# A change to a kernel

A Trainium2 kernel in raw Bass. Each change is traced through the code before it is run; then its result is given, and at the end why.

## The inputs

From the reference program:

~~~python
kernel_name = 'mk_perceiver_d2_seqx_r4_d91a01'
~~~

The reference program's inputs, by name, type and shape:

~~~text
x: float32 [2, 64, 256]
ctx_2048: float32 [2, 1024, 512]
L0_xattn_Wq: float32 [256, 1024]
L0_xattn_Wkv: float32 [512, 2048]
L0_xattn_null_kv: float32 [2, 64]
L0_xattn_Wout: float32 [1024, 256]
L0_xattn_ln_scale: float32 [256]
L0_xattn_ln_bias: float32 [256]
L0_attn_Wq: float32 [256, 256]
L0_attn_Wk: float32 [256, 256]
L0_attn_Wv: float32 [256, 256]
L0_attn_Wo: float32 [256, 256]
L0_attn_bo: float32 [256]
L0_attn_ln_g: float32 [256]
L0_attn_ln_b: float32 [256]
L0_attn_q_gamma: float32 [64]
L0_attn_k_gamma: float32 [64]
L0_ffn_gate_w1: float32 [256, 256]
L0_ffn_gate_b1: float32 [256]
L0_ffn_gate_w2: float32 [8, 256]
L0_ffn_gate_b2: float32 [8]
L0_ffn_W1: float32 [1024, 256]
L0_ffn_b1: float32 [1024]
L0_ffn_W2: float32 [256, 1024]
L0_ffn_b2: float32 [256]
L0_ffn_TW1: float32 [8, 1024, 256]
L0_ffn_Tb1: float32 [8, 1024]
L0_ffn_TW2: float32 [8, 256, 1024]
L0_ffn_Tb2: float32 [8, 256]
L1_xattn_w_qkv: float32 [768, 256]
L1_xattn_w_proj: float32 [256, 256]
L1_xattn_b_proj: float32 [256]
L1_attn_norm_w: float32 [256]
L1_attn_in_w: float32 [1288, 256]
L1_attn_conv_w: float32 [768, 4]
L1_attn_conv_b: float32 [768]
L1_attn_dt_bias: float32 [8]
L1_attn_A_log: float32 [8]
L1_attn_D_param: float32 [8]
L1_attn_gnorm_w: float32 [512]
L1_attn_out_w: float32 [256, 512]
L1_attn_scorer_w1: float32 [64, 256]
L1_attn_scorer_w2: float32 [1, 64]
L1_attn_summ_w: float32 [64, 256]
L1_attn_q_w: float32 [64, 256]
L1_attn_k_w: float32 [64, 64]
L1_attn_v_w: float32 [256, 64]
L1_attn_gate_w: float32 [256, 512]
L1_ffn_W1: float32 [8, 256, 1024]
L1_ffn_b1: float32 [8, 1024]
L1_ffn_W2: float32 [8, 1024, 256]
L1_ffn_b2: float32 [8, 256]
L1_ffn_Wr: float32 [256, 8]
L1_ffn_br: float32 [8]
~~~

## The kernel

This version passes the check below. Parts that the changes do not touch are left out, as marked.

~~~python
from contextlib import ExitStack
import concourse.bass as bass
import numpy as np
from concourse import mybir
ALU = mybir.AluOpType
ACT = mybir.ActivationFunctionType
F32 = mybir.dt.float32
F32R = mybir.dt.float32r
AX_X = mybir.AxisListType.X
P = 128
B, NQ, DIM = 2, 64, 256
TOK = B * NQ
NCTX, CTX = 1024, 512
KT = DIM // P
CT = CTX // P
KEYT = NCTX // P
H0, DH0 = 16, 64
INNER = H0 * DH0
PAIRS = H0 // 2
# ... lines 20 to 29 left out
XM = [(part, hf, k) for hf in range(2) for part in range(2) for k in range(KT)]
XM_BANK = (1, 7, 2, 3, 6, 0, 1, 7)
XM_AT = [[XM.index((part, hf, k)) for hf, k in QUARTERS] for part in range(2)]
GIVEN_MOE = 7
UNIT = 2048
TERMS = ((0, 0), (0, 1), (1, 0))
UNITS = (["wq", "wk0", "wk1", "wv0", "wv1", "wout", "att", "f1b"] + [f"f1e{e}" for e in range(E)]
         + ["f2b"] + [f"f2e{e}" for e in range(E)] + ["xat", "mb1", "mb2", "mb3"]
         + [f"m1e{e}" for e in range(E)] + [f"m2e{e}" for e in range(E)])
SPLIT = [u for u in UNITS if u[:3] in ("f1e", "f2b", "f2e", "m1e", "m2e")]
RELEASE = {u: n + 1 for n, u in enumerate([u for u in UNITS if u not in SPLIT])}
HALF, SLOTS = UNIT // 2, 4
# ... lines 42 to 51 left out
def slot_free(p):
    if p < SLOTS:
        return "units_used", RELEASE["wout" if p < 2 else "att"]
# ... lines 55 to 67 left out
NR, NA, NB, NC = 4, 5, 3, 4
CONST = {}
COLS = {}
VECS = {}
def _lay(table, items):
    at = 0
    for name, n in items:
        table[name] = (at, at + n)
        at += n
    return at
# ... lines 78 to 80 left out
NCOLS = _lay(COLS, [("gate_b1", KT), ("conv_w", CHT * TAPS), ("conv_b", CHT), ("nk", 1), ("gw2", KT * E),
                    ("wr", KT * E), ("D", DIN // P), ("gnorm_w", DIN // P)])
NVECS = _lay(VECS, [("ln_scale", DIM), ("ln_bias", DIM), ("ln_g", DIM), ("ln_b", DIM), ("bo", DIM),
                    ("qk_gamma", 2 * DH0), ("gate_b2", E), ("nv", DH0), ("b_proj", DIM), ("norm_w", DIM),
                    ("dt_bias", NH), ("A_log", NH), ("sw2", SD), ("br", E)])
BIAS1, BIAS2 = (0, F), (F, F + DIM)
NROWS = F + DIM
N_RSQRT, RSQRT_QK, RSQRT_PAIR = 9, 3, 6
ROWT = B * PAIRS
GROUPS = ROWT // 2
# ... lines 91 to 97 stand in the diff
        need = []
        before = last.get(place)
        if before in SPLIT:
            need += [lo_done(half_of(before, n)) for n in range(2)]
        count = max(RELEASE.get(before, 0), RELEASE.get(after, 0))
        if count:
# ... lines 104 to 111 stand in the diff
    for n, unit in enumerate(units[:freed]):
        place = cycle[n % len(cycle)]
        put(unit, place, after="wout" if n < len(cycle) else None)
    for n in range(NC):
        put(units[freed + n], NR + NA + NB + n, after="xat")
    for n, unit in enumerate(units[freed + NC:]):
        put(unit, cycle[(freed + n) % len(cycle)])
    return plan
PLAN = plan_places()
PLACE = {unit: place for unit, place, _ in PLAN}
LANDED = {unit: 16 * sum(1 for _, q, _ in PLAN[:n + 1] if q == place) for n, (unit, place, _) in enumerate(PLAN)}
# ... lines 123 to 126 left out
def cut(base, at, *free):
    n = 1
    for f in free:
        n *= f
    ap = base[:, at:at + n]
    if len(free) == 1:
        return ap
    axes = "abcd"[:len(free)]
    return ap.rearrange(f"p ({' '.join(axes)}) -> p {' '.join(axes)}", **dict(zip(axes, free)))
ONCE = {
    "tensor_made": [
        "null_ps", "out0_ps", "qkT_ps", "simA_ps", "ptA_ps", "outA_ps", "gh_ps", "g_ps",
# ... lines 139 to 145 left out
    "vector_made": [
        "null_sb", "nv_ready", "qk_ready", "simA_max", "probsA", "hm_ready", "rsel_ready", "o1_ready", "xbc_sbV",
# ... lines 148 to 150 left out
def perceiver_kernel(nc, x_in, ctx_in, ctxT_in, units_in, const_in, cols_in, vecs_in, rows_in, gate_in, out):
    with ExitStack() as stack:
        def sb(name, *free):
            return stack.enter_context(nc.sbuf_tensor(name, [P, *free], F32))
        names = {}
        def ev(name):
            if name not in names:
                names[name] = stack.enter_context(nc.semaphore(name))
            return names[name]
        ticked = {kind: [] for kind in ONCE}
        def made(name):
            kind = next(k for k, results in ONCE.items() if name in results)
            return ev(kind), ONCE[kind].index(name) + 1
        def tick(name):
            kind = next(k for k, results in ONCE.items() if name in results)
            ticked[kind].append(name)
            assert ticked[kind] == ONCE[kind][:len(ticked[kind])], "ONCE is not in the program's order"
            return ev(kind), 1
        with ExitStack() as pairs:
            def pair(name, *free):
                return [pairs.enter_context(nc.sbuf_tensor(name + half, [P, *free], F32R)) for half in ("_hi", "_lo")]
            CXT = pair("ctx_turned", CT, NCTX)
            CXN = pair("ctx_split", KEYT, CTX)
            QP = pair("q_keys", CT, PAIRS, P)
            PT = pair("probs_turned", KEYT, 2 * P)
        ctxmem = sb("ctxmem", 8 * UNIT)
        ctxT = cut(ctxmem, 0, B, KT, NCTX)
        ctxN = cut(ctxmem, B * KT * NCTX, B, KEYT, DIM)
        arena = sb("arena", NA * UNIT)
        with ExitStack() as pairs:
            acts = pairs.enter_context(nc.sbuf_tensor("acts", [P, 3 * UNIT], F32R))
        scr = sb("scr", 3 * UNIT)
# ... lines 183 to 185 left out
        fixed = sb("fixed", NR * UNIT)
        pbuf = sb("pbuf", 4 * 1152)
        work = sb("work", PAIRS * TOK)
        const = sb("const", NCONST)
        cols = sb("cols", NCOLS)
# ... lines 191 to 195 left out
        xT = sb("xT", KT, TOK)
# ... lines 197 to 200 left out
        def p_(name):
            return cols[:, COLS[name][0]:COLS[name][1]]
        def v_(name):
            return vecs[:, VECS[name][0]:VECS[name][1]]
        def unit(name):
            n = PLACE[name]
            if n < NR:
                return fixed[:, n * UNIT:(n + 1) * UNIT]
            if n < NR + NA:
                return arena[:, (n - NR) * UNIT:(n - NR + 1) * UNIT]
            n = (n - NR - NA + NC) % (NB + NC)
            return ctxmem[:, n * UNIT:(n + 1) * UNIT]
        ident = c_("ident")
        cw = p_("conv_w").rearrange("p (t k) -> p t k", t=CHT)
        W = [stack.enter_context(nc.psum_tensor(f"W{n}", [P, 1024], F32)) for n in range(4)]
        def bank(n):
            return W[n // 2][:, 512 * (n % 2):512 * (n % 2) + 512]
# ... lines 218 to 222 left out
        stat = cut(small, 16, ROWT, 2)
        null_s = cut(small, 48, B * PAIRS)
        negm = cut(small, 64, B * PAIRS)
        rinv0, w_null = cut(small, 80, ROWT), cut(small, 96, ROWT)
# ... lines 227 to 231 left out
        selfmax = cut(small, 176, B * PAIRS)
        z1 = cut(small, 192, B * PAIRS, 2)
        z1s, rinv1 = cut(small, 224, B * PAIRS), cut(small, 240, B * PAIRS)
# ... lines 235 to 240 left out
        rmax, rsel, rneg, rz, gate = (cut(small, 304 + n, 1) for n in range(5))
        top = scr[:, UNIT:]
        op = [cut(top, 1024 * n, CT, 4, NQ) for n in range(2)]
        oT0 = cut(top, 2048, PAIRS, TOK)
# ... lines 245 to 251 stand in the diff
        QK, QKT, PA = cut(scr, 0, 512), cut(scr, 512, 4, TOK), cut(scr, 1024, HA, TOK)
        SA, PTA, SQ = cut(scr, 1536, HA, NQ), cut(scr, 1792, HA, TOK), cut(scr, 2304, 512)
        XS = [cut(acts, UNIT * n, E, KT, TOK) for n in range(2)]
        UTS = [cut(acts, 2 * UNIT + F * n, FT, TOK) for n in range(2)]
        HNS = [cut(acts, 2 * UNIT + F + DIM * n, DIM) for n in range(2)]
        DM = cut(acts, 2 * UNIT, E * TOK)
        U = cut(work, 0, F)
        HG, HM, GT = cut(pbuf, 0, KT, TOK), cut(pbuf, 256, KT, B * E), cut(pbuf, 304, TOK)
        MASKT = cut(pbuf, 0, TOK)
        def w_slot(part, p):
            n = p % SLOTS
            return WH[:, n, :] if part == 0 else (WL01[:, n, :] if n < 2 else WL23[:, n - 2, :])
        def half_in(p):
            return unit(SPLIT[p // 2])[:, (p % 2) * HALF:(p % 2 + 1) * HALF]
        QZ = cut(scr, 0, 2, B, 8, NQ)
        PT1 = [cut(scr, 2048 + 1152 * n, 9, TOK) for n in range(2)]
        SELF, K1 = cut(scr, 4352, B, PAIRS, NQ), cut(scr, 5888, 2, TOK)
        PV = cut(ctxmem, (NB + NC) * UNIT, ROWT, P)
        RSEL, RB, OT1 = cut(work, 0, ROWT, 32), cut(work, 512, KT, TOK), cut(work, 768, KT, TOK)
        probs1 = cut(pbuf, 0, 4, 1152)
        XP, C1 = cut(scr, 0, CHT, B, PAD), cut(scr, 832, CHT, TOK)
        XC, TH = cut(scr, 1600, CHT, TOK), cut(scr, 2368, CHT * TOK)
        ZS, ZT, ZW = cut(scr, 3136, DIN), cut(scr, 3648, DIN), cut(scr, 4160, DIN)
        DTX, Y2, GM = cut(scr, 4672, DIN), cut(scr, 5184, DIN), cut(scr, 5696, TOK)
        DX = cut(scr, 0, DIN)
        EX, MT = cut(pbuf, 0, NH, TOK), cut(pbuf, 1024, NH, TOK)
        YA, YGT, YSQ = cut(pbuf, 2048, DIN), cut(pbuf, 2560, 4, TOK), cut(scr, 3648, DIN)
        PQ, KM, VM = cut(pbuf, 3072, 2, TOK), cut(pbuf, 3328, TOK), cut(pbuf, 3456, DIM)
        SCB, SCT, CMP, CMP2, KEEP, KEEPS = (cut(pbuf, 3712 + P * n, P) for n in range(6))
        LG, PEN, PM, PMT = (cut(work, P * n, P) for n in range(4))
        RET, RETT = cut(work, 512, DIM), cut(work, 768, KT, TOK)
        GTH, G1 = cut(scr, 832, DIM), cut(scr, 1088, DIM)
        uses67 = []
        for g in range(GROUPS):
# ... lines 286 to 303 stand in the diff
        @block.sync
        def _(sync):
            sync.dma_start(x[:, :], x_in).then_inc(ev("x_in"), 16)
            first = CONST["ones"][0]
            sync.dma_start(const[:, 0:first], const_in[:, 0:first]).then_inc(ev("const_in"), 16)
            def load(n):
                name, place, waits = PLAN[n]
# ... lines 311 to 318 stand in the diff
                load(n)
                if PLAN[n][0] == "f2e0":
                    for b in range(B):
                        sync.dma_start(ctxT[:, b], ctxT_in[b, 0:DIM].rearrange("(c p) k -> p c k", p=P))\
                            .then_inc(ev("ctxT_in"), 16)
                        sync.dma_start(ctxN[:, b], ctx_in[b, :, DIM:].rearrange("(t p) c -> p t c", p=P))\
# ... lines 325 to 327 left out
                    sync.dma_start(bias_rows[0:E, :], rows_in[E + 1:2 * E + 1, :]).then_inc(ev("rows2_in"), 16)
            sync.wait_ge(ev("y_used"), 2 * (E + 1))
            sync.dma_start(out, x[:, :]).then_inc(ev("stored"), 16)
            sync.wait_ge(ev("stored"), 16)
# ... lines 332 to 343 stand in the diff
                    pool.wait_ge(ev(f"place{PLACE[u]}"), LANDED[u])
                    pool.wait_ge(ev(slot_free(p)[0]), slot_free(p)[1])
                    pool.tensor_copy(w_slot(0, p), half_in(p)).then_inc(ev(hi_done(p)[0]), 1)
                else:
                    pool.wait_ge(ev(hi_done(p)[0]), hi_done(p)[1])
                    pool.tensor_tensor(w_slot(1, p), half_in(p), f32(w_slot(0, p)), ALU.subtract)\
                        .then_inc(ev(lo_done(p)[0]), 1)
            pool.wait_ge(ev("const_in"), 16)
            for n in range(N_RSQRT):
                pool.wait_ge(ev("var_ready"), n + 1)
                src, dst, wide = {RSQRT_QK: (ssq, rqk, 8), RSQRT_PAIR: (ve2, rstd2, 2)}.get(n, (ve, rstd, 1))
# ... lines 355 to 364 stand in the diff
                            pool.dma_start(gatew, gate_in).then_inc(ev("gatew_in"), 16)
                if n == 1:
                    pool.memset(PA, 0.0).then_inc(ev("pa_zero"), 1)
                if n == RSQRT_QK:
# ... lines 369 to 390 left out
        def _(act):
            turned = [0]
            def keep_xT(ps):
                turned[0] += 1
                act.wait_ge(ev("xT_ps"), turned[0])
                act.copy(xT[:, :, :], ps[:, 0:DIM].rearrange("p (k t) -> p k t", k=KT)).then_inc(ev("xT_sb"), 1)
            def keep_w_hi(u, halves=(0, 1)):
                for p in [half_of(u, n) for n in halves]:
                    act.wait_ge(ev(f"place{PLACE[u]}"), LANDED[u])
                    act.wait_ge(ev(slot_free(p)[0]), slot_free(p)[1])
                    act.copy(w_slot(0, p), half_in(p)).then_inc(ev(hi_done(p)[0]), 1)
            def hidden(n, func):
# ... lines 403 to 408 left out
                    act.activation(U[:, hf * 512:(hf + 1) * 512], bank(4 + hf), func).then_inc(ev("u_ready"), 1)
                for hf in range(2):
                    act.wait_ge(ev("uT_ps"), 2 * n + hf + 1)
                    act.copy(UTS[0][:, 4 * hf:4 * hf + 4, :], bank(6 + hf).rearrange("p (t m) -> p t m", t=4))\
# ... lines 413 to 422 stand in the diff
                    act.wait_ge(ev("sim_done"), TURN)
# ... lines 424 to 437 stand in the diff
                    act.copy(PT[0][:, 4 * c:4 * c + 4, (r % 2) * P:(r % 2 + 1) * P],
                             bank(4 + c).rearrange("p (t m) -> p t m", t=4)).then_inc(ev("ph_sb"), 1)
            def keep_op(g):
                for c in range(CT):
                    act.wait_ge(ev("op_ps"), CT * g + c + 1)
                    if g >= 2 and c == 0:
                        act.wait_ge(ev("oT_ps"), g - 1)
                    act.copy(op[g % 2][:, c], bank67("op_sb", CT * g + c)[:, 0:2 * P].rearrange("p (h q) -> p h q", h=4))\
                        .then_inc(ev("op_sb"), 1)
            def softmax0(r):
                for n in SPLIT_AT.get(r, ()):
                    keep_hi(n)
# ... lines 450 to 452 left out
                act.activation(probs0[:, r % 2, :], W[r % 2][:, :], ACT.Exp, bias=negm[:, r:r + 1],
                               accum_out=stat[:, r, 1:2]).then_inc(ev("exp_done"), 1)
                act.activation(stat[:, r, 0:1], null_s[:, r:r + 1], ACT.Exp, bias=negm[:, r:r + 1])\
# ... lines 456 to 476 stand in the diff
            act.activation(SQ, bank(2), ACT.Square).then_inc(*tick("sq_ready"))
            act.wait_ge(ev("qkv_ps"), 2)
            act.copy(vsb[:, :], bank(3)[:, 0:DIM]).then_inc(ev("v_sb"), 1)
            act.wait_ge(*made("qkT_ps"))
            act.copy(QKT, bank(4).rearrange("p (t m) -> p t m", t=4)).then_inc(*tick("qkT_sb"))
            keep_w_hi("f1e0", [1])
            act.wait_ge(*made("simA_max"))
            act.activation(SA, SA, ACT.Exp, scale=DH0 ** -0.5).then_inc(*tick("simA_exp"))
            act.wait_ge(*made("ptA_ps"))
            act.copy(PTA, bank(7).rearrange("p (t m) -> p t m", t=4)).then_inc(*tick("ptA_sb"))
# ... lines 487 to 490 left out
            act.wait_ge(ev("cols_in"), 16)
            for o in range(KT):
                act.activation(HG[:, o, :], bank(1)[:, o * P:(o + 1) * P], ACT.Relu, bias=p_("gate_b1")[:, o:o + 1])\
# ... lines 494 to 496 left out
            for e in range(E):
                for b in range(B):
                    act.mul(XS[0][:, e, :, b * NQ:(b + 1) * NQ], xT[:, :, b * NQ:(b + 1) * NQ], gmix[:, b, e:e + 1])\
# ... lines 500 to 502 left out
                if e == 2:
                    act.wait_ge(ev("gT_ps"), 1)
                    act.copy(GT[0:E + 1, :], bank(3)[0:E + 1, 0:TOK]).then_inc(*tick("gT_sb"))
# ... lines 506 to 512 left out
            act.copy(K1, bank(7)[:, 0:DIM].rearrange("p (i t) -> p i t", i=KT)).then_inc(*tick("k1_sb"))
            act.wait_ge(*made("v1_ps"))
            act.copy(vsb[:, :], bank(6)[:, 0:DIM]).then_inc(ev("v_sb"), 1)
            act.wait_ge(ev("pads_zero"), 4)
            for r in range(ROWT + 2):
                if r >= 2:
                    q = r - 2
                    for n, (t, bk) in enumerate(((0, 4), (6, 7))):
# ... lines 521 to 523 left out
                        act.copy(PT1[q % 2][:, t:t + 3, :], bank(bk)[:, 0:3 * P].rearrange("p (t m) -> p t m", t=3))\
                            .then_inc(ev("pt1_sbA"), 1)
                if r < ROWT:
                    b, j = r % 2, r // 2
                    m = b * PAIRS + j
# ... lines 529 to 531 left out
                    act.activation(probs1[:, r % 4, 0:NCTX], W[r % 2][:, :], ACT.Exp, bias=negm[:, m:m + 1],
# ... lines 533 to 536 left out
            act.copy(RB, bank(1)[:, 0:DIM].rearrange("p (i t) -> p i t", i=KT)).then_inc(*tick("rb_sb"))
# ... lines 538 to 540 left out
            act.copy(XP[:, 4:6, :, TAPS - 1:], bank(3)[:, 0:2 * TOK].rearrange("p (t b q) -> p t b q", t=2, b=B))\
# ... lines 542 to 546 left out
            for t in range(CHT):
                act.activation(C1[:, t, :].rearrange("p (b q) -> p b q", b=B), XP[:, t, :, TAPS - 1:], ACT.Identity,
                               bias=p_("conv_b")[:, t:t + 1], scale=cw[:, t, TAPS - 1:TAPS]).then_inc(ev("tap3"), 1)
# ... lines 550 to 556 left out
            act.copy(cums, bank(5)[:, 0:NH]).then_inc(*tick("cums"))
            act.wait_ge(*made("cums"))
            for h in range(NH):
                ex = act.activation(EX[:, h, :], W[1][:, h * TOK:(h + 1) * TOK], ACT.Exp, bias=cums[:, h:h + 1])
            ex.then_inc(*tick("ex_ready"))
            act.wait_ge(*made("G_ps"))
            act.mul(GM, bank(6)[:, 0:TOK], 0.25).then_inc(*tick("gm_ready"))
# ... lines 564 to 567 left out
            act.copy(PQ[0:SD], bank(2)[0:SD, 0:2 * TOK].rearrange("p (n t) -> p n t", n=2)).then_inc(*tick("pq_sb"))
# ... lines 569 to 571 left out
            act.copy(KM[0:SD, :], bank(3)[0:SD, 0:TOK]).then_inc(*tick("km_sb"))
            act.wait_ge(*made("vm_ps"))
            act.copy(VM, bank(4)[:, 0:DIM]).then_inc(*tick("vm_sb"))
# ... lines 575 to 577 left out
            act.copy(PMT, bank(0)[:, 0:P]).then_inc(*tick("pmT_sb"))
            act.wait_ge(*made("retT_ps"))
            act.copy(RETT, bank(3)[:, 0:DIM].rearrange("p (k t) -> p k t", k=KT)).then_inc(*tick("retT_sb"))
# ... lines 581 to 584 left out
            act.copy(HNS[0], hn[:, :]).then_inc(*tick("hn_hi"))
# ... lines 586 to 588 left out
            act.copy(MASKT[0:E, :], bank(0)[0:E, 0:TOK]).then_inc(*tick("maskT_sb"))
            for n, (hf, k) in enumerate(QUARTERS):
                act.wait_ge(ev("xm_ps"), XM_AT[0][n] + 1)
                act.copy(XS[0][:, 4 * hf:4 * hf + 4, k, :], bank(XM_BANK[XM_AT[0][n]]).rearrange("p (e t) -> p e t", e=4))\
# ... lines 593 to 600 left out
        def _(dve):
# ... lines 602 to 614 left out
            def moments(src):
                step(dve.bn_stats(st6, src))
                step(dve.bn_aggr(mv, st6))
            def norm(src, dst, eps):
                moments(src)
                rsqrt(dve.tensor_scalar(ve, mv[:, 1:2], eps, None, ALU.add))
                return dve.tensor_scalar(dst, src, mv[:, 0:1], rstd, ALU.subtract, ALU.mult)
# ... lines 622 to 624 left out
            def keep_w_lo(u, halves=(0, 1)):
                for p in [half_of(u, n) for n in halves]:
                    if lo_maker(p) == "vector":
                        dve.wait_ge(ev(hi_done(p)[0]), hi_done(p)[1])
                        dve.tensor_tensor(w_slot(1, p), half_in(p), f32(w_slot(0, p)), ALU.subtract)\
                            .then_inc(ev(lo_done(p)[0]), 1)
            def use_hidden(n):
                for hf in range(2):
# ... lines 633 to 659 stand in the diff
                    at = (slice(None), slice(4 * c, 4 * c + 4), slice((r % 2) * P, (r % 2 + 1) * P))
                    dve.tensor_tensor(PT[1][at], bank(4 + c).rearrange("p (t m) -> p t m", t=4), f32(PT[0][at]),
                                      ALU.subtract).then_inc(ev("pl_sb"), 1)
            def keep_heads(g):
# ... lines 664 to 667 left out
            def softmax0(r):
                dve.wait_ge(ev("sim_done"), r + 1)
                step(dve.tensor_reduce(mx[:, r % 2:r % 2 + 1], W[r % 2][:, :], AX_X, ALU.max))
                dve.tensor_scalar(negm[:, r:r + 1], mx[:, r % 2:r % 2 + 1], null_s[:, r:r + 1], -1.0, ALU.max, ALU.mult)\
                    .then_inc(ev("negm_ready"), 1)
                for n in SPLIT_AT.get(r, ()):
                    keep_lo(n)
# ... lines 675 to 678 left out
            def null_probs(g):
                dve.wait_ge(ev("rinv_ready"), 2 * g + 2)
                step(dve.tensor_tensor(w_null[:, 2 * g:2 * g + 2], stat[:, 2 * g:2 * g + 2, 0], rinv0[:, 2 * g:2 * g + 2],
                                       ALU.mult))
                if g >= 2:
# ... lines 684 to 702 stand in the diff
                    dve.wait_ge(ev("vecs_in"), 16)
                    dve.tensor_tensor(NVL, bc(v_("nv"), 1, 2), bc(c_("headof"), 2, DH0), ALU.mult).then_inc(*tick("nv_ready"))
                    step(dve.tensor_tensor(x[:, :], x[:, :], v_("ln_bias"), ALU.add))
                if r % 2 == 1:
                    null_probs(r // 2)
                if r % 2 == 0 and r >= 4:
# ... lines 709 to 714 stand in the diff
            rsqrt(dve.tensor_scalar(ve, mv[:, 1:2], 1e-6, None, ALU.add),
                  lambda: dve.scalar_tensor_tensor(out=xn[:, :], in0=bank(0)[:, 0:DIM], scalar=mv[:, 0:1], in1=v_("ln_scale"),
                                                   op0=ALU.subtract, op1=ALU.mult))
            step(dve.scalar_tensor_tensor(out=x[:, :], in0=xn[:, :], scalar=rstd, in1=x[:, :], op0=ALU.mult, op1=ALU.add))
            moments(x[:, :])
            rsqrt(twice_normed(ve, 1e-5),
                  lambda: dve.scalar_tensor_tensor(out=xn[:, :], in0=x[:, :], scalar=mv[:, 0:1], in1=v_("ln_g"),
                                                   op0=ALU.subtract, op1=ALU.mult))
# ... lines 723 to 727 left out
            rsqrt(dve.tensor_scalar(ssq, ssq, 1.0 / DH0, 1e-16, ALU.mult, ALU.max),
# ... lines 729 to 731 left out
            dve.tensor_tensor(qk8, qk8, bc(rqk, 2, DH0), ALU.mult).then_inc(*tick("qk_ready"))
            dve.wait_ge(*made("simA_ps"))
            sa4 = SA.rearrange("p (i m) q -> p i m q", m=2)
            for b in range(B):
                for m in range(2):
                    ins = dve.tensor_copy(sa4[b * NQ:(b + 1) * NQ, :, m, :],
                                          bank(5 + m)[b * NQ:(b + 1) * NQ, 0:2 * TOK]
# ... lines 739 to 741 left out
            dve.tensor_tensor(SA, SA, bc(smax, 2, NQ), ALU.subtract).then_inc(*tick("simA_max"))
# ... lines 743 to 756 left out
            dve.wait_ge(ev("cols_in"), 16)
            dve.tensor_tensor(HM.rearrange("p k (b e) -> p k b e", b=B),
                              bc(p_("gw2").rearrange("p (k e) -> p k e", k=KT), 2, B), bc(hmean, 3, E), ALU.mult)\
# ... lines 760 to 769 left out
            for e in range(E):
                for b in range(B):
                    dve.wait_ge(ev("xh_ready"), B * e + b + 1)
                    dve.scalar_tensor_tensor(out=XS[1][:, e, :, b * NQ:(b + 1) * NQ], in0=xT[:, :, b * NQ:(b + 1) * NQ],
                                             scalar=gmix[:, b, e:e + 1], in1=f32(XS[0][:, e, :, b * NQ:(b + 1) * NQ]),
                                             op0=ALU.mult, op1=ALU.subtract).then_inc(ev("xl_ready"), 1)
# ... lines 776 to 792 left out
            for i in range(2):
                for b in range(B):
                    dve.tensor_tensor(QZ[:, i, b], bc(bank(5)[:, i * TOK + b * NQ:i * TOK + (b + 1) * NQ], 1, 8),
                                      bc(c_("hmask"), 2, NQ), ALU.mult).then_inc(ev("qz_ready"), 1)
            for r in range(ROWT + 4):
# ... lines 798 to 801 left out
                if r < ROWT:
                    m = (r % 2) * PAIRS + r // 2
                    dve.wait_ge(ev("sim1_done"), r + 1)
                    step(dve.tensor_reduce(mx[:, r % 2:r % 2 + 1], W[r % 2][:, :], AX_X, ALU.max))
                    if r < B:
                        dve.wait_ge(ev("self_ps"), r + 1)
                        dve.tensor_copy(SELF[:, r], bank((4, 7)[r]).rearrange("p (j q) -> p j q", j=PAIRS))\
                            .then_inc(ev("self_sb"), 1)
                        dve.wait_ge(ev("self_sb"), r + 1)
                        step(dve.tensor_reduce(selfmax[:, r * PAIRS:(r + 1) * PAIRS], SELF[:, r], AX_X, ALU.max))
                    dve.tensor_scalar(negm[:, m:m + 1], mx[:, r % 2:r % 2 + 1], selfmax[:, m:m + 1], -1.0, ALU.max, ALU.mult)\
                        .then_inc(ev("negm1_ready"), 1)
                if 2 <= r < ROWT + 2:
# ... lines 815 to 820 left out
                if r == ROWT:
                    dve.wait_ge(ev("exp1_done"), ROWT)
                    step(dve.tensor_tensor(z1s, z1[:, :, 0], z1[:, :, 1], ALU.add))
                    step(dve.reciprocal(rinv1, z1s))
                    dve.tensor_tensor(RSEL, bc(rinv1, 2, 32), bc(c_("ownhead"), 1, ROWT), ALU.mult)\
# ... lines 826 to 834 left out
            rsqrt(twice_normed(ve2[:, 1:2], 1e-5),
                  lambda: dve.scalar_tensor_tensor(out=xn[:, :], in0=x[:, :], scalar=mv[:, 0:1], in1=v_("norm_w"),
                                                   op0=ALU.subtract, op1=ALU.mult))
# ... lines 838 to 878 left out
            step(dve.scalar_tensor_tensor(out=DX.rearrange(t4, t=4), in0=XC[:, 0:4, :], scalar=0.5, in1=bc(p_("D"), 2, TOK),
                                          op0=ALU.mult, op1=ALU.mult))
            step(dve.scalar_tensor_tensor(out=ZW.rearrange(t4, t=4), in0=ZS.rearrange(t4, t=4), scalar=0.5,
                                          in1=bc(p_("gnorm_w"), 2, TOK), op0=ALU.mult, op1=ALU.mult))
# ... lines 883 to 932 left out
            dve.tensor_tensor(HNS[1], hn[:, :], f32(HNS[0]), ALU.subtract).then_inc(*tick("hn_lo"))
# ... lines 934 to 940 left out
            for hf in range(2):
                dve.tensor_tensor(DM.rearrange("p (e t) -> p e t", e=E)[:, 4 * hf:4 * hf + 4], bc(ident, 1, 4),
                                  bc(mask[:, 4 * hf:4 * hf + 4], 2, TOK), ALU.mult).then_inc(ev("dm_ready"), 1)
            dve.tensor_scalar(rneg, rmax, -1.0, None, ALU.mult).then_inc(*tick("rneg"))
            for n, (hf, k) in enumerate(QUARTERS):
# ... lines 946 to 969 left out
        def _(pe):
            turned, taken = [0], [0]
            def need(u):
                pe.wait_ge(ev(f"place{PLACE[u]}"), LANDED[u])
            def stay_warm(n, times):
                for _ in range(times):
                    pe.matmul(bank(n)[:, 0:P], ident, ident, start=True, stop=True)
# ... lines 977 to 980 left out
            def turn_x(dst, src, let_go=False):
                taken[0] += 1
                pe.wait_ge(ev("xn_ready"), taken[0])
                mm = pe.transpose(dst[:, 0:P], src[:, 0:P], ident)
                if let_go:
                    mm.then_inc(ev("units_used"), 1)
                kept_turned(pe.transpose(dst[:, P:2 * P], src[:, P:2 * P], ident))
# ... lines 988 to 1019 stand in the diff
                    for c in range(CT):
                        if j == 0 and kh == 0:
                            pe.wait_ge(ev("ctx_lo"), 8 * b + c + 1)
                        for n, (a, z) in enumerate(TERMS):
# ... lines 1024 to 1035 stand in the diff
                        mm = pe.transpose(bank(4 + c)[:, t * P:(t + 1) * P],
                                          probs0[:, r % 2, (4 * c + t) * P:(4 * c + t + 1) * P], ident)
                    mm.then_inc(ev("pt_ps"), 1)
            def free67(kind, n):
                at = uses67.index((kind, n))
                if at >= 2:
                    before, m = uses67[at - 2]
                    pe.wait_ge(ev(before), m + 1)
                return bank67(kind, n)
            def attend(g):
                pe.wait_ge(ev("pl_sb"), 4 * (g + 1))
                if g % (GROUPS // B) == 0:
                    pe.wait_ge(ev("ctx_lo"), 8 if g == 0 else CHUNKS)
                for c in range(CT):
                    ps = free67("op_sb", CT * g + c)[:, 0:2 * P]
                    for t in range(KEYT):
# ... lines 1052 to 1059 stand in the diff
                    need("wv0")
                    need("wv1")
                    pe.wait_ge(*made("nv_ready"))
                ps = free67("oT_sb", g)
# ... lines 1064 to 1066 left out
                pe.wait_ge(ev("op_sb"), CT * (g + 1))
                for jj in range(2):
                    for c in range(CT):
                        wv = unit("wv0" if c < 2 else "wv1").rearrange("p (c n) -> p c n", c=2)
                        for hh in range(2):
                            h = 4 * (g % (GROUPS // B)) + 2 * jj + hh
                            mm = pe.matmul(ps[hh * DH0:(hh + 1) * DH0, jj * NQ:(jj + 1) * NQ],
                                           wv[:, c % 2, h * DH0:(h + 1) * DH0], op[g % 2][:, c, 2 * jj + hh, :],
                                           start=False, stop=(c == CT - 1), skip_group_check=True)
# ... lines 1076 to 1100 stand in the diff
                    project_heads(r // 2 - 2)
                if r >= 1:
                    turn_probs(r - 1)
            need("wout")
            wo = unit("wout").rearrange("p (j n) -> p j n", j=PAIRS)
            def project_out(pairs):
                for j in pairs:
                    mm = pe.matmul(bank(0)[:, 0:DIM], oT0[:, j, :], wo[:, j, :], start=(j == 0), stop=(j == PAIRS - 1))
                    if j == PAIRS - 2:
                        mm.then_inc(ev("units_used"), 1)
                return mm
            pe.wait_ge(ev("oT_sb"), GROUPS - 1)
            pe.wait_ge(ev("exp_done"), ROWT)
            project_out(range(PAIRS - 2))
# ... lines 1115 to 1117 left out
            project_out(range(PAIRS - 2, PAIRS)).then_inc(*tick("out0_ps"))
            stay_warm(3, 17)
            turn_x(bank(1), xn, let_go=True)
            need("att")
            wa = unit("att")[:, 0:KT * 768].rearrange("p (k n) -> p k n", k=KT)
            wo = unit("att")[:, KT * 768:].rearrange("p (k n) -> p k n", k=KT)
            for lo, hi in ((0, 512), (512, 768)):
                for k in range(KT):
                    mm = pe.matmul(W[1][:, lo:hi], xT[:, k, :], wa[:, k, lo:hi], start=(k == 0), stop=(k == KT - 1))
                mm.then_inc(ev("qkv_ps"), 1)
            stay_warm(6, 14)
# ... lines 1129 to 1133 left out
            for h in range(HA):
                o = DH0 * (h % 2)
                mm = pe.matmul(bank(5 + h % 2)[:, (h // 2) * P:(h // 2 + 1) * P], QKT[o:o + DH0, h // 2, :],
                               QKT[o:o + DH0, 2 + h // 2, :], start=True, stop=True)
            mm.then_inc(*tick("simA_ps"))
            stay_warm(4, 17)
# ... lines 1140 to 1145 left out
            for h in range(HA):
                o = DH0 * (h % 2)
                mm = pe.matmul(bank(0)[o:o + DH0, (h // 2) * P:(h // 2 + 1) * P], vsb[:, h * DH0:(h + 1) * DH0],
# ... lines 1149 to 1153 left out
            stay_warm(3, 9)
# ... lines 1155 to 1168 left out
            def layer1(u, e, biases=None):
# ... lines 1170 to 1173 left out
                def products(p):
                    k = p % 2
                    for hf in range(2):
                        for n, (a, z) in enumerate(TERMS):
# ... lines 1178 to 1184 left out
            w = unit("f1b").rearrange("p (k n) -> p k n", k=KT)
            need("f1b")
# ... lines 1187 to 1189 left out
            mm.then_inc(ev("units_used"), 1)
# ... lines 1191 to 1210 left out
            def layer2(u, n):
                if n % (E + 1) >= 4:
                    pe.wait_ge(ev("y_used"), n - 3)
                def products(p):
                    if u in ("f2b", "m2e0"):
                        pe.wait_ge(ev("ul_sb"), 2 * (n // (E + 1)) + p % 2 + 1)
                    for t in range(4 * (p % 2), 4 * (p % 2) + 4):
                        for i, (a, z) in enumerate(TERMS):
# ... lines 1219 to 1255 left out
            pe.wait_ge(ev("ctxT_in"), 16 * B)
# ... lines 1257 to 1280 left out
            def attend1(r):
# ... lines 1282 to 1286 left out
                for t in range(9):
                    v = ctxN[:, b, t, 32 * j:32 * j + 32] if t < 8 else vsb[:, 32 * j:32 * j + 32]
                    at = 32 * (t % 4)
# ... lines 1290 to 1306 left out
            pe.wait_ge(ev("pv1_sb"), ROWT // 4)
# ... lines 1308 to 1337 left out
            for t in range(4):
# ... lines 1339 to 1341 left out
                if t == 0:
                    mm.then_inc(ev("units_used"), 1)
# ... lines 1344 to 1450 left out
    for a, rows in parts:
# ... lines 1452 to 1458 left out
def _lay_units(i):
    wk, wv = i["L0_xattn_Wkv"][:, :INNER].T, i["L0_xattn_Wkv"][:, INNER:]
    att = np.concatenate([i["L0_attn_Wq"], i["L0_attn_Wk"], i["L0_attn_Wv"]]).T
# ... lines 1462 to 1489 left out
def kernel(**inputs):
# ... lines 1491 to 1493 left out
    nk = i["L0_xattn_null_kv"][0][:, None]
# ... lines 1495 to 1526 left out
~~~

## The check

Each version is built for the chip and then run in the instruction-level simulator with its race detector on. The run must end, and the outputs must be finite and agree with the reference within bounds. A version can fail by a data race, a semaphore race, a deadlock, NaN or inf, wrong values, a read of memory that it has not written, or a refusal by the build. The simulator fills memory that was never written with NaN and refuses most reads of bytes that still belong to an earlier tile. The race detector takes semaphore waits and drains, with what follows from them, as order. Queue order serves between TensorE's matmuls and transposes, except in the row-tile case below; on another engine it does not order a compute instruction's write after an earlier compute instruction's read, whatever the distance. It also counts as data races, when nothing orders them, two engines on one PSUM bank and 32-partition quadrant, reads included; two matmuls from different row tiles of one tiling mode into one bank and quadrant; and two Pool instructions in which different Q7 cores both read or both write the same 16 partitions, the cores being counted from each operand's start partition. A wait on an engine's compute instruction covers its earlier compute instructions. Most reads of SBUF or PSUM bytes last written under another tensor's name are refused, padding included.

## Change 1, to the kernel above

~~~diff
--- before.py
+++ after.py
@@ -91,7 +91,9 @@
 CHUNKS, CHUNK = 16, 1024
 TURN = PAIRS
 SPLIT_AT = {0: (4, 5), 1: (6,), 2: (7,), TURN - 1: (8, 9), TURN: (12, 13), TURN + 1: (14,), TURN + 2: (15,)}
-SPLIT_AT_Q = {(b, 2 * k + 1): n for b, first in ((0, 0), (1, 10)) for k, n in enumerate(range(first, 4 + 8 * b))}
+SPLIT_IN_TURN = (10, 11)
+QK_SET = (0, 1, 2, 3, 3, 2, 3, 2)
+QK_AFTER = {j: 1 + max(i for i in range(j) if QK_SET[i] == QK_SET[j]) for j in range(4, PAIRS)}
 def plan_places():
     last, plan = {}, []
     def put(unit, place, after=None):
@@ -104,8 +106,10 @@
             need.append(("units_used", count))
         last[place] = unit
         plan.append((unit, place, need))
-    for unit, place in zip(UNITS[:7], (0, 1, 2, 3, 0, 1, 2)):
+    for unit, place in zip(UNITS[:7], (0, 1, 2, 3, 2, 0, 1)):
         put(unit, place)
+        if unit in ("wout", "att"):
+            plan[-1][2].append(("ql_sb", PAIRS + (PAIRS // 2 if unit == "wout" else PAIRS)))
     cycle = list(range(NR, NR + NA + NB))
     units = UNITS[UNITS.index("f1b"):]
     freed = units.index("xat") + 1 + len(cycle)
@@ -245,7 +249,7 @@
         probs0 = cut(pbuf, 0, 2, NCTX)
         stage = [cut(top, 3072, CHUNK), cut(pbuf, 2048, CHUNK)] \
             + [cut(fixed, PLACE["wv0"] * UNIT + n * CHUNK, CHUNK) for n in range(2)]
-        QB = [cut(work, 0, PAIRS, P), cut(pbuf, 3072, PAIRS, P)]
+        QF = cut(work, 0, PAIRS, TOK)
         NVL = cut(vsb, 0, 2, DH0)
         DW = [cut(hn, P * n, 2, NQ) for n in range(2)]
         gatew = cut(pbuf, 4096, KT, DIM)
@@ -286,18 +290,27 @@
             uses67 += [("op_sb", CT * g + c) for c in range(CT)] + [("oT_sb", g)]
         def bank67(kind, n):
             return bank(6 + uses67.index((kind, n)) % 2)
-        def qp_bank(j):
-            return bank(j % 4).rearrange("p (c m) -> p c m", c=CT)
+        def q_keys(j, b):
+            return W[QK_SET[j]][:, :].rearrange("p (h c b q) -> p c h b q", h=2, c=CT, b=B)[:, :, :, b, :]
+        def q_raw(j):
+            at = PLACE["wq" if j < PAIRS // 2 else "wk0"] * UNIT + (j % (PAIRS // 2)) * CT * P
+            return cut(fixed, at, CT, 2, NQ)
+        def q_split(part, j):
+            return QP[part][:, :, j, :].rearrange("p c (h q) -> p c h q", h=2)
         def chunk_of(n, part):
             k = n % 4
             return CXT[part][:, k, :] if n % 8 < 4 else CXN[part][:, 2 * k:2 * k + 2, :]
         def stage_no(n):
             return n if n < 4 else n % 2
         def chunk_in(n):
-            return ev(f"chunk{stage_no(n)}"), 16 * (1 if n < 4 else n // 2)
+            return (ev(f"first_chunk{n}"), 16) if n < 4 else (ev(f"chunk{stage_no(n)}"), 16 * (n // 2 - 1))
         def stage_of(n):
             st = stage[stage_no(n)]
             return st if n % 8 < 4 else st.rearrange("p (t c) -> p t c", t=2)
+        def chunk_src(n):
+            b, k = n // 8, n % 4
+            return ctxT_in[b, k * P:(k + 1) * P] if n % 8 < 4 else \
+                ctx_in[b, 2 * k * P:2 * (k + 1) * P].rearrange("(t p) c -> p t c", p=P)
         def f32(ap):
             return ap.bitcast(F32)
         block = stack.enter_context(nc.Block())
@@ -311,8 +324,11 @@
                 for sem, count in waits:
                     sync.wait_ge(ev(sem), count)
                 sync.dma_start(unit(name), units_in[UNITS.index(name)]).then_inc(ev(f"place{place}"), 16)
-            for n in range(3):
+            for n in range(2):
                 load(n)
+            for n in range(4):
+                sync.dma_start(stage_of(n), chunk_src(n)).then_inc(chunk_in(n)[0], 16)
+            load(2)
             sync.dma_start(const[:, first:], const_in[:, first:]).then_inc(ev("const2_in"), 16)
             sync.wait_ge(ev("ctx_lo"), 4)
             for n in range(3, len(PLAN)):
@@ -332,12 +348,8 @@
         @block.gpsimd
         def _(pool):
             def load_chunk(n):
-                b, k = n // 8, n % 4
-                if n >= 4:
-                    pool.wait_ge(ev("ctx_lo"), n - 3 if n < 6 else n - 1)
-                src = ctxT_in[b, k * P:(k + 1) * P] if n % 8 < 4 else \
-                    ctx_in[b, 2 * k * P:2 * (k + 1) * P].rearrange("(t p) c -> p t c", p=P)
-                pool.dma_start(stage_of(n), src).then_inc(chunk_in(n)[0], 16)
+                pool.wait_ge(ev("ctx_lo"), n - 3 if n < 6 else n - 1)
+                pool.dma_start(stage_of(n), chunk_src(n)).then_inc(chunk_in(n)[0], 16)
             def keep_w(part, p):
                 if part == 0:
                     u = SPLIT[p // 2]
@@ -355,10 +367,9 @@
                 pool.tensor_tensor(dst, src, c_("neghalf").to_broadcast([P, wide]), ALU.pow)\
                     .then_inc(ev("rstd_ready"), 1)
                 if n == 0:
-                    for k in range(CHUNKS):
+                    pool.dma_start(cols[:, :], cols_in).then_inc(ev("cols_in"), 16)
+                    for k in range(4, CHUNKS):
                         load_chunk(k)
-                        if k == 3:
-                            pool.dma_start(cols[:, :], cols_in).then_inc(ev("cols_in"), 16)
                         if k == 7:
                             pool.dma_start(vecs[:, :], vecs_in.partition_broadcast(P)).then_inc(ev("vecs_in"), 16)
                             pool.dma_start(bias_rows[0:E + 1, :], rows_in[0:E + 1, :]).then_inc(ev("rows_in"), 16)
@@ -413,10 +424,7 @@
                         .then_inc(ev("uh_sb"), 1)
             keep_xT(bank(4))
             act.wait_ge(ev("qT_ps"), 1)
-            act.wait_ge(ev("qb_zero"), B)
-            for b in range(B):
-                act.mul(QB[b][0:DH0, :, 0:NQ],
-                        W[3][0:DH0].rearrange("p (j t) -> p j t", j=PAIRS)[:, :, b * NQ:(b + 1) * NQ], DH0 ** -0.5).then_inc(ev("q_sbA"), 1)
+            act.mul(QF[:, 0:4], bank(6).rearrange("p (j t) -> p j t", j=4), DH0 ** -0.5).then_inc(ev("qf_sbA"), 1)
             def keep_hi(n):
                 act.wait_ge(*chunk_in(n))
                 if n == 8:
@@ -424,14 +432,16 @@
                 if n == 12:
                     act.wait_ge(ev("op_ps"), CT * GROUPS // 2)
                 act.copy(chunk_of(n, 0), stage_of(n)).then_inc(ev("ctx_hi"), 1)
-            def keep_q_hi(b):
-                if b:
-                    act.wait_ge(ev("sim_done"), TURN)
-                for j in range(PAIRS):
-                    act.wait_ge(ev("qp_ps"), b * PAIRS + j + 1)
-                    act.copy(QP[0][:, :, j, :], qp_bank(j)).then_inc(ev("qh_sb"), 1)
-                    if (b, j) in SPLIT_AT_Q:
-                        keep_hi(SPLIT_AT_Q[b, j])
+            def keep_q(j):
+                act.wait_ge(ev("qp_ps"), j + 1)
+                act.copy(q_raw(j), q_keys(j, 1)).then_inc(ev("q_raw"), 1)
+                act.copy(q_split(0, j), q_keys(j, 0)).then_inc(ev("qh_sb"), 1)
+                if j < 4:
+                    keep_hi(j)
+            def keep_q_hi(j):
+                act.wait_ge(ev("sim_done"), j + 1)
+                act.wait_ge(ev("q_raw"), j + 1)
+                act.copy(q_split(0, j), q_raw(j)).then_inc(ev("qh_sb"), 1)
             def keep_probs_hi(r):
                 for c in range(2):
                     act.wait_ge(ev("pt_ps"), 2 * r + c + 1)
@@ -456,21 +466,29 @@
                     .then_inc(ev("p0_done"), 1)
                 act.wait_ge(ev("rinv_ready"), r + 1)
                 act.mul(probs0[:, r % 2, :], probs0[:, r % 2, :], rinv0[:, r:r + 1]).then_inc(ev("probs_ready"), 1)
-            keep_q_hi(0)
+            for j in range(6):
+                keep_q(j)
             act.wait_ge(*made("null_sb"))
             for r in range(ROWT + 1):
                 if r == TURN:
                     keep_probs_hi(r - 1)
-                    keep_q_hi(1)
+                    for n in SPLIT_IN_TURN:
+                        keep_hi(n)
+                    keep_q_hi(r - 1)
                     keep_op(r // 2 - 1)
                 if r < ROWT:
                     softmax0(r)
                 if r == TURN:
                     continue
+                if r == 0:
+                    for j in range(6, PAIRS):
+                        keep_q(j)
                 if r % 2 == 1 and r >= 3 and r != TURN + 1:
                     keep_op((r - 3) // 2)
                 if r >= 1:
                     keep_probs_hi(r - 1)
+                if 1 <= r < TURN:
+                    keep_q_hi(r - 1)
             keep_op(GROUPS - 1)
             keep_xT(bank(1))
             act.wait_ge(ev("qkv_ps"), 1)
@@ -633,27 +651,21 @@
                     dve.wait_ge(ev("uh_sb"), 2 * n + hf + 1)
                     dve.tensor_tensor(UTS[1][:, 4 * hf:4 * hf + 4, :], bank(6 + hf).rearrange("p (t m) -> p t m", t=4),
                                       f32(UTS[0][:, 4 * hf:4 * hf + 4, :]), ALU.subtract).then_inc(ev("ul_sb"), 1)
-            for b in range(B):
-                dve.memset(QB[b], 0.0).then_inc(ev("qb_zero"), 1)
             dve.wait_ge(ev("x_in"), 16)
             give(norm(x[:, :], xn[:, :], 1e-5))
-            dve.wait_ge(ev("qT_ps"), 1)
-            dve.wait_ge(ev("qb_zero"), B)
-            for b in range(B):
-                dve.tensor_scalar(QB[b][DH0:P, :, NQ:P],
-                                  W[3][DH0:P].rearrange("p (j t) -> p j t", j=PAIRS)[:, :, b * NQ:(b + 1) * NQ],
-                                  DH0 ** -0.5, None, ALU.mult).then_inc(ev("q_sbV"), 1)
+            dve.wait_ge(ev("qT_ps"), 2)
+            dve.tensor_scalar(QF[:, 4:8], bank(7).rearrange("p (j t) -> p j t", j=4), DH0 ** -0.5, None, ALU.mult)\
+                .then_inc(ev("qf_sbV"), 1)
             def keep_lo(n):
                 dve.wait_ge(ev("ctx_hi"), n + 1)
                 dve.tensor_tensor(chunk_of(n, 1), stage_of(n), f32(chunk_of(n, 0)), ALU.subtract)\
                     .then_inc(ev("ctx_lo"), 1)
-            def keep_q_lo(b):
-                for j in range(PAIRS):
-                    dve.wait_ge(ev("qh_sb"), b * PAIRS + j + 1)
-                    dve.tensor_tensor(QP[1][:, :, j, :], qp_bank(j), f32(QP[0][:, :, j, :]), ALU.subtract)\
-                        .then_inc(ev("ql_sb"), 1)
-                    if (b, j) in SPLIT_AT_Q:
-                        keep_lo(SPLIT_AT_Q[b, j])
+            def keep_q_lo(b, j):
+                dve.wait_ge(ev("qh_sb"), b * PAIRS + j + 1)
+                dve.tensor_tensor(q_split(1, j), q_raw(j) if b else q_keys(j, 0), f32(q_split(0, j)), ALU.subtract)\
+                    .then_inc(ev("ql_sb"), 1)
+                if b == 0 and j < 4:
+                    keep_lo(j)
             def keep_probs_lo(r):
                 for c in range(2):
                     dve.wait_ge(ev("ph_sb"), 2 * r + c + 1)
@@ -684,19 +696,28 @@
                     dve.wait_ge(ev("oT_ps"), g - 1)
                 dve.tensor_tensor(DW[g % 2], bc(c_("fold"), 1, 2), bc(w_null[:, 2 * g:2 * g + 2], 2, NQ), ALU.mult)\
                     .then_inc(ev("dw_ready"), 1)
-            keep_q_lo(0)
+            for j in range(4):
+                keep_q_lo(0, j)
             dve.wait_ge(*made("null_ps"))
-            dve.tensor_copy(null_s, bank(5)[:, 0:ROWT]).then_inc(*tick("null_sb"))
+            dve.tensor_copy(null_s[0:NQ], bank(2)[0:NQ, 0:ROWT])
+            dve.tensor_copy(null_s[NQ:P], bank(3)[NQ:P, 0:ROWT]).then_inc(*tick("null_sb"))
             dve.wait_ge(*made("null_sb"))
+            for j in range(4, 6):
+                keep_q_lo(0, j)
             for r in range(ROWT + 1):
                 if r == TURN:
                     keep_heads(r // 2 - 2)
                     keep_probs_lo(r - 1)
-                    keep_q_lo(1)
+                    for n in SPLIT_IN_TURN:
+                        keep_lo(n)
+                    keep_q_lo(1, r - 1)
                 if r < ROWT:
                     softmax0(r)
                 if r == TURN:
                     continue
+                if r == 0:
+                    for j in range(6, PAIRS):
+                        keep_q_lo(0, j)
                 if r == 0:
                     dve.wait_ge(ev("const2_in"), 16)
                 if r == 2:
@@ -709,6 +730,8 @@
                     keep_heads(r // 2 - 2)
                 if r >= 1:
                     keep_probs_lo(r - 1)
+                if 1 <= r < TURN:
+                    keep_q_lo(1, r - 1)
             keep_heads(GROUPS - 1)
             dve.wait_ge(*made("out0_ps"))
             moments(bank(0)[:, 0:DIM])
@@ -988,32 +1011,42 @@
             pe.wait_ge(ev("const_in"), 16)
             stay_warm(0, 5)
             turn_x(bank(4), xn)
-            stay_warm(0, 9)
             wq = unit("wq").rearrange("p (k n) -> p k n", k=KT)
             need("wq")
             for j in range(PAIRS):
                 for k in range(KT):
                     mm = pe.matmul(W[3][:, j * P:(j + 1) * P], wq[:, k, j * P:(j + 1) * P], xT[:, k, :],
                                    start=(k == 0), stop=(k == KT - 1))
-            mm.then_inc(ev("qT_ps"), 1)
-            def query_keys(b):
-                pe.wait_ge(ev("q_sbA"), b + 1)
-                pe.wait_ge(ev("q_sbV"), b + 1)
-                for j in range(PAIRS):
-                    u = "wk0" if j < 4 else "wk1"
-                    wk = unit(u).rearrange("p (j c) -> p j c", j=4)
-                    if b == 0 and j % 4 == 0:
-                        need(u)
-                    if j >= 4:
-                        pe.wait_ge(ev("ql_sb"), b * PAIRS + j - 3)
-                    for c in range(CT):
-                        mm = pe.matmul(qp_bank(j)[:, c, :], wk[:, j % 4, c * P:(c + 1) * P], QB[b][:, j, :],
-                                       start=True, stop=True)
-                    mm.then_inc(ev("qp_ps"), 1)
+                if j % 4 == 3:
+                    mm.then_inc(ev("qT_ps"), 1)
+            def query_keys(j):
+                u = "wk0" if j < 4 else "wk1"
+                wk = unit(u).rearrange("p (j c) -> p j c", j=4)
+                if j == 0:
+                    need("wk0")
+                    pe.wait_ge(ev("qf_sbA"), 1)
+                if j == 3:
+                    pe.wait_ge(ev("qf_sbV"), 1)
+                if j == 4:
+                    need("wk1")
+                if j >= 4:
+                    pe.wait_ge(ev("ql_sb"), QK_AFTER[j])
+                    pe.wait_ge(ev("q_raw"), QK_AFTER[j])
+                for c in range(CT):
+                    for hh in range(2):
+                        rows = slice(hh * DH0, (hh + 1) * DH0)
+                        mm = pe.matmul(W[QK_SET[j]][:, (hh * CT + c) * P:(hh * CT + c + 1) * P],
+                                       wk[rows, j % 4, c * P:(c + 1) * P], QF[rows, j, :], start=True, stop=True)
+                        if j % 4 == 0 and c == hh == 0:
+                            mm.then_inc(ev("units_used"), 1)
+                mm.then_inc(ev("qp_ps"), 1)
             def sim(r):
                 b, j = r // PAIRS, r % PAIRS
-                if j == 0:
-                    pe.wait_ge(ev("ql_sb"), (b + 1) * PAIRS)
+                pe.wait_ge(ev("ql_sb"), r + 1)
+                if r == 0:
+                    pe.wait_ge(ev("q_raw"), 1)
+                if r == 1:
+                    pe.wait_ge(*made("null_sb"))
                 if r >= 2:
                     pe.wait_ge(ev("exp_done"), r - 1)
                 for kh in range(2):
@@ -1024,12 +1057,15 @@
                             mm = pe.matmul(W[r % 2][:, kh * 512:(kh + 1) * 512], QP[a][:, c, j, :],
                                            CXT[z][:, c, kh * 512:(kh + 1) * 512], start=(c == 0 and n == 0),
                                            stop=(c == CT - 1 and n == 2))
+                            if r == 1 and kh == c == n == 0:
+                                mm.then_inc(ev("units_used"), 1)
                 mm.then_inc(ev("sim_done"), 1)
             def turn_probs(r):
                 pe.wait_ge(ev("probs_ready"), r + 1)
                 for c in range(2):
                     if r == 0:
-                        pe.wait_ge(*made("null_sb"))
+                        pe.wait_ge(ev("ql_sb"), PAIRS)
+                        pe.wait_ge(ev("q_raw"), PAIRS)
                     else:
                         pe.wait_ge(ev("pl_sb"), 2 * r - 1 + c)
                     for t in range(4):
@@ -1052,8 +1088,6 @@
                         for n, (a, z) in enumerate(TERMS):
                             mm = pe.matmul(ps, CXN[a][:, t, c * P:(c + 1) * P], PT[z][:, t, :],
                                            start=(t == 0 and n == 0), stop=(t == KEYT - 1 and n == 2))
-                            if 2 * g + 2 == TURN and c == 0 and t == 0 and n < 2:
-                                mm.then_inc(ev("units_used"), 1)
                     mm.then_inc(ev("op_ps"), 1)
             def project_heads(g):
                 if g == 0:
@@ -1076,25 +1110,30 @@
                         if g == GROUPS - 1 and jj == 1 and c == 1:
                             mm.then_inc(ev("units_used"), 1)
                 mm.then_inc(ev("oT_ps"), 1)
-            query_keys(0)
-            pe.wait_ge(ev("cols_in"), 16)
-            pe.wait_ge(ev("q_sbA"), B)
-            pe.wait_ge(ev("q_sbV"), B)
-            for r in range(ROWT):
-                mm = pe.matmul(bank(5)[:, r:r + 1], QB[r // PAIRS][:, r % PAIRS, :], p_("nk"), start=True, stop=True)
-                if r == 0:
-                    mm.then_inc(ev("units_used"), 1)
-            mm.then_inc(*tick("null_ps"))
+            for j in range(4):
+                query_keys(j)
             for r in range(ROWT + 1):
                 if r == TURN:
                     project_heads(r // 2 - 2)
                     turn_probs(r - 1)
-                    query_keys(1)
                     attend(r // 2 - 1)
                 if r < ROWT:
                     sim(r)
                 if r == TURN:
                     continue
+                if r == 0:
+                    pe.wait_ge(ev("cols_in"), 16)
+                    pe.wait_ge(ev("ql_sb"), 2)
+                    pe.wait_ge(ev("q_raw"), 2)
+                    for n in range(ROWT):
+                        b, j = n // PAIRS, n % PAIRS
+                        for hh in range(2):
+                            rows = slice(hh * DH0, (hh + 1) * DH0)
+                            mm = pe.matmul(bank(2 + hh)[rows, n:n + 1], QF[rows, j, b * NQ:(b + 1) * NQ], p_("nk")[rows],
+                                           start=True, stop=True)
+                    mm.then_inc(*tick("null_ps"))
+                    for j in range(4, PAIRS):
+                        query_keys(j)
                 if r % 2 == 1 and r >= 3 and r != TURN + 1:
                     attend((r - 3) // 2)
                 if r % 2 == 0 and r >= 4:
~~~

### Trace

1. The hunks in order.
 - Constants: `SPLIT_AT_Q` goes; `SPLIT_IN_TURN`, `QK_SET`, `QK_AFTER` come.
 - Plan: wv1, wout and att move to places 2, 0 and 1; wout and att gain `ql_sb` waits.
 - Buffers: `QB` (work and pbuf) becomes `QF` in work, 8*128 = 1024 columns.
 - Views: `q_keys` (two banks per set), `q_raw` (in `fixed`), `q_split` (QP); `chunk_in` uses `first_chunk0..3`, then `chunk0/1`.
 - Sync loads chunks 0-3; Pool loads 4-15, with cols first.
 - ACT: QF low half, `keep_q`, `keep_q_hi`, reordered loop.
 - DVE: QF high half, `keep_q_lo`, null_s in two halves, reordered loop.
 - PE: half-row matmuls in `query_keys`, null matmuls in banks 2 and 3, moved `units_used` increments, new waits.

2. Place releases. The non-split order gives wq 1, wk0 2, wk1 3. PE increments at the first matmul of `query_keys(0)`, of `query_keys(4)`, and of `sim(1)`: values 1, 2, 3. The removed increments were one in the null loop and two in `attend`, also three, so later counts stay aligned. At 1 all qT matmuls have run; at 2 all wk0 users (j = 0..3); at 3 all wk1 users (j = 4..7, issued in r = 0). The Trainium skill states that matmuls complete in program order. wv1 in place 2 waits for 3, wout in place 0 for 1, att in place 1 for 2.

3. `q_raw` occupies places 0 and 1: four pieces of 4*128 = 512 fill 2048 exactly. Could ACT overwrite weights still being read? `q_raw(0)` follows `qp_ps` 1, after every wq matmul. `q_raw(4)` follows `qp_ps` 5, after every wk0 read. Could wout land too early? It waits `ql_sb` 8+4 = 12, the DVE read of `q_raw(3)`; that step waited `qh_sb` 12, after ACT's read. att waits 16, which covers `q_raw(7)`. Both are ordered.

4. Is the sync queue stuck there? wv0 waits `ctx_lo` 4 and wv1 `units_used` 3; both are issued before wout's `ql_sb` 12, which comes at r = 4. `project_heads(0)` at r = 4 needs only wv0 and wv1. att's 16 comes in the TURN block, and wout is needed only after the loop. No cycle appears.

5. Chunks. Stages 2 and 3 lie in place 3; wv0 loads there after `ctx_lo` 4. Chunk 4 waits `ctx_lo` 1 (stage 0 free), 5 waits 2, 6 waits 5, 7 waits 6, 15 waits 14. `chunk_in`: n = 4 and 5 give 16, n = 6 gives 32, n = 14 gives 16*6 = 96, the sixth load on chunk0. The `first_chunk` names give each of the first four its own semaphore. Splitting order on both ACT and DVE is 0-3, 4, 5, 6, 7, 8, 9, 10, 11, 12..15, matching `n + 1` in `ctx_hi`. Chunk 10 needs `ctx_lo` 9, made at r = 7, before the TURN block.

6. QF. qT j = 0..3 fills bank 6 and increments `qT_ps` to 1; ACT reads bank 6 while PE fills bank 7. DVE reads bank 7 at `qT_ps` 2. `query_keys(0)` waits for ACT's half and `query_keys(3)`, the first to write W[3], for DVE's. So QF 4..7 is ready before j = 4, and neither bank is overwritten under a reader. QF replaces block zeros with row slices 0:64 and 64:128, so no zeroed memory is needed.

7. Row tiles. Each pair issues K = 64 matmuls at rows 0 and 64. Do these share a bank? hh = 0 covers columns 0..511, hh = 1 columns 512..1023 of W: different banks. Reuse of a set keeps row 0 on the even bank and row 64 on the odd one. Null matmuls keep that too: bank 2 rows 0:64, bank 3 rows 64:128. Their tile positions (0,0) and (64,64) match the operand and output starts, legal in the skill's tiling section.

8. Set reuse. `QK_AFTER` is 4, 3, 5, 6 for j = 4..7, from sets 3, 2, 3, 2. Each waits both `ql_sb` and `q_raw`, so DVE's and ACT's reads of the old contents are over. `sim(0)` overwrites W[0] after `ql_sb` 1 and `q_raw` 1. Null columns overwrite W[1] after 2 and 2. `sim(1)` overwrites those after `null_sb`, whose increment on the second DVE copy covers the first. `turn_probs(0)` enters banks 4 and 5 after 8 and 8, which also frees banks 6 and 7 for `attend(0)`. ACT reads `q_keys(j,1)` then `q_keys(j,0)`; DVE reads only after `qh_sb`, so they do not collide on a bank.

9. Is there a startup cycle? PE does keys 0..3, `sim(0)`, null, then keys 4, 5, 6, 7. ACT does `keep_q` 0..3 with chunks 0..3, then 4 and 5, then `null_sb`. DVE does lo 0..3, the null copy, lo 4 and 5. `sim(0)` needs `ctx_lo` 4, made within DVE's first four. Keys 6 needs counts 5 and keys 7 counts 6, both made before either loop. ACT and DVE take 6 and 7 after `softmax0(0)`, which needs only `sim(0)`, null_s and chunks 4 and 5. PE's `turn_probs(0)` wait for 8 follows. It closes.

10. QP reuse. At r = 1 ACT writes batch 1, pair 0 over QP[0]; it waits `sim_done` 1, and `sim(0)` itself waited `ql_sb` 1, so DVE's read of the hi half is covered. DVE's QP[1] write follows `qh_sb` 9. Middle r = 4: pair 3 after `sim_done` 4, `ql_sb` 12. Last, TURN: pair 7 after `sim_done` 8, `ql_sb` 16. `sim(8)` needs 9 and `ctx_lo` 12; chunks 10 and 11 split in the TURN block. ACT's batch 1 read of `q_raw` also has its explicit `q_raw` wait, sufficient despite relaxed same-engine order.

11. TURN. ACT's chunk 12 waits `op_ps` 16, from `attend(3)`, which PE issues before `sim(8)`. `attend(3)` needs `pl_sb` 16, made by DVE before its chunk 10. `keep_op(3)` precedes ACT's `softmax0(8)`. No mutual wait arises.

12. Shapes and values. `q_keys(j,b)`, `q_raw` and `q_split` are all P,4,2,64. DVE needs three free dimensions at most, as the passing HM product does with its broadcast. Null column n = b*8+j holds head 2j on partitions 0:64 and 2j+1 above, the same meaning as the block-diagonal form. The scale is already in QF, and all sums are single start/stop groups. The names of views stay within `work` and `fixed`, so no other tensor's bytes are read. Semaphores grow by two (first_chunk 4 for chunk2 and chunk3; three names swapped for three); the total cannot be formed from the printed lines.

13. Weighing: no fault was found. The riskiest access is `q_raw` inside weight places, closed by `plan[-1][2].append(("ql_sb", ...))` on one side and `act.wait_ge(ev("qp_ps"), j + 1)` on the other. Remaining doubt lies in the semaphore total and omitted lines. The forecast is a pass.

Verdict before the run: it passes the check (chance of passing: 80 in 100).

### Result

The version passed the check. It also gave the right result on a Trainium2 chip.

## Why change 1 passed

A near version failed with a data race:

~~~text
PsumBankConflict: PSUM bank conflict (core 0): DVE READ(W0) and the earlier Activation READ(W0) both use PSUM bank 0, partitions 0-31, and nothing orders them: the earlier instruction is Activation instruction #5 and engine DVE is only synchronized with Activation instructions through #3.
Prior Instruction I-298 : ACT TensorCopy out=[dt.float32@fixed_set:[[8192, 128], [1, 512]]] in=[dt.float32@W0_set+64:[[1024, 128], [128, 4], [512, 2], [1, 64]]]  update:S[q_raw]++1
[cut]
~~~

From that version to this one:

~~~diff
--- before.py
+++ after.py
@@ -304,5 +304,5 @@
             return n if n < 4 else n % 2
         def chunk_in(n):
-            return ev(f"chunk{stage_no(n)}"), 16 * (1 if n < 4 else n // 2)
+            return (ev(f"first_chunk{n}"), 16) if n < 4 else (ev(f"chunk{stage_no(n)}"), 16 * (n // 2 - 1))
         def stage_of(n):
             st = stage[stage_no(n)]
@@ -435,8 +435,8 @@
             def keep_q(j):
                 act.wait_ge(ev("qp_ps"), j + 1)
+                act.copy(q_raw(j), q_keys(j, 1)).then_inc(ev("q_raw"), 1)
                 act.copy(q_split(0, j), q_keys(j, 0)).then_inc(ev("qh_sb"), 1)
                 if j < 4:
                     keep_hi(j)
-                act.copy(q_raw(j), q_keys(j, 1)).then_inc(ev("q_raw"), 1)
             def keep_q_hi(j):
                 act.wait_ge(ev("sim_done"), j + 1)
~~~

The place most easily broken is two engines reading one PSUM set. For each j, ACT reads `q_keys(j, 1)` and `q_keys(j, 0)` and DVE reads `q_keys(j, 0)`, all from the same banks of `W[QK_SET[j]]`. Bytes do not matter. The PSUM page states that ScalarE and VectorE on one bank and quadrant collide, reads included, and the check counts the same.

DVE's only gate there is `dve.wait_ge(ev("qh_sb"), b * PAIRS + j + 1)`. In this version `act.copy(q_raw(j), q_keys(j, 1))` is issued before the copy that increments `qh_sb`. Under the check's rule a wait on an engine's compute instruction covers its earlier compute instructions, so both ACT reads are over before DVE starts.

In the near version the `q_raw` copy stood last, after `keep_hi(j)`. Its message names that copy, I-298, reading `W0_set+64` and incrementing `q_raw`, as instruction #5, while DVE was synchronized only through #3. Counting the printed ACT instructions, #3 is likely the `q_split` copy that raised `qh_sb`, and the DVE read likely `keep_q_lo(0, 0)`. Moving one line puts the `q_raw` read under the existing wait.

PE's reuse of a set is guarded separately, by waits on both `ql_sb` and `q_raw`.

The trace in hindsight. The forecast was right. Step 8 decided it: "ACT reads `q_keys(j,1)` then `q_keys(j,0)`; DVE reads only after `qh_sb`" is exactly the order that the near version lacked. Step 13 ranked `q_raw` in the weight places as the riskiest access; the near run failed instead on the PSUM read pair, which step 8 had already closed.

Recounts agree: `QK_AFTER` 4, 3, 5, 6; chunk 14 at 96; `ql_sb` 12 and 16; `op_ps` 16; two semaphores more.

The semaphore total left open in steps 12 and 13 rested on left-out lines; the pass shows that it fits.

To carry over. When one engine's PSUM read is added beside another engine's read of the same bank and quadrant, check that the wait already used to order them covers the last of the first engine's reads, as one raised by that read or by a later compute instruction of that engine does, and not only an earlier one, even where the bytes are disjoint.
